# A change to a kernel

A Trainium2 kernel in raw Bass. Each change is traced through the code before it is run; then its result is given, and at the end why.

## The inputs

From the reference program:

~~~python
kernel_name = 'mk_seq_preln_d1_jaxref_r8_396c38'
~~~

The reference program's inputs, by name, type and shape:

~~~text
L0_attn_hidden_states: float32 [8, 256, 128]
L0_attn_gate_w: float32 [128, 8]
L0_attn_ln_w: float32 [8, 128]
L0_attn_w_up: float32 [8, 128, 512]
L0_attn_conv_w: float32 [8, 256, 4]
L0_attn_conv_b: float32 [8, 256]
L0_attn_q_w: float32 [8, 64, 4, 4]
L0_attn_k_w: float32 [8, 64, 4, 4]
L0_attn_v_w: float32 [8, 64, 4, 4]
L0_attn_ig_w: float32 [8, 768, 4]
L0_attn_ig_b: float32 [8, 4]
L0_attn_fg_w: float32 [8, 768, 4]
L0_attn_fg_b: float32 [8, 4]
L0_attn_on_w: float32 [8, 256]
L0_attn_skip_w: float32 [8, 256]
L0_attn_w_down: float32 [8, 256, 128]
L0_ffn_router_w: float32 [8, 128]
L0_ffn_w_gate: float32 [8, 128, 256]
L0_ffn_w_up: float32 [8, 128, 256]
L0_ffn_w_down: float32 [8, 256, 128]
~~~

## The kernel

This version passes the check below. Parts that the changes do not touch are left out, as marked.

~~~python
from contextlib import ExitStack
import concourse.bass as bass
from concourse import mybir
ALU = mybir.AluOpType
ACT = mybir.ActivationFunctionType
F32 = mybir.dt.float32
BF16 = mybir.dt.bfloat16
I32 = mybir.dt.int32
U32 = mybir.dt.uint32
AXX = mybir.AxisListType.X
P = 128
NTOK, D = 2048, 128
TT = NTOK // P
E, TOPK = 8, 2
I = 256
CH = I // P
NH, QB = 4, 4
DH = I // NH
NB = P // QB
TS = 256
HV = TS // P
NA = (TOPK * NTOK + E * (P - 1)) // P
NBIG = TOPK * NTOK // TS
NSM = NA - HV * NBIG
NT = NBIG + NSM
LAST = (NBIG - 1) * TS - (NBIG * TS + NSM * P)
DN = TT // 4
LNT = (NT, (TOPK * (NTOK - DN * P) + E * (P - 1)) // P)
FROM = (0, DN)
WAYS = (1, 4)
RG, RB, RY = 4, 4, 3
PAIRS = TOPK * NTOK
EPS = 1e-5
CELL_EPS = 1e-6
EXP_MAX = 85.0
assert LNT[1] <= NA <= P and P * 2 * TT == PAIRS and NSM == E - 1
WC, WZ, KQ, WV = 0, I, 2 * I, 3 * I
GX, GC = 4 * I, 4 * I + NH
CB, SK, ON = GC + CH * NH, GC + CH * NH + CH, GC + CH * NH + 2 * CH
IB = ON + CH
REC = IB + NH
K, CELL_QK = 7, 5
R2I, R2G, R2H, R2Y = 12, 2, 3, 4
N2 = LNT[1]
GATE, UP, DOWN, REC2 = 0, I, 2 * I, 2 * I + CH * D
def at_least(eng, sem, value):
    if not isinstance(value, int) or value > 0:
        eng.wait_ge(sem, value)
def program(nc, hidden, gate_w, ln_w, w_up, conv_w, conv_b, q_w, k_w, v_w, ig_w, ig_b, on_w,
            skip_w, w_down, router_w, f_gate, f_up, f_down, out):
    with ExitStack() as ctx:
        def sb(name, shape, dt=F32):
            return ctx.enter_context(nc.sbuf_tensor(name, shape, dt))
        def sem(name):
            return ctx.enter_context(nc.semaphore(name))
        psum = ctx.enter_context(nc.psum_tensor("psum", [P, 8, 512], F32))
        bank = [psum[:, i, :] for i in range(8)]
        xrows = nc.dram_tensor("xrows", [NTOK, D], F32, kind="Internal").ap()
        xslots = nc.dram_tensor("xslots", [N2 * P, D + 1], F32, kind="Internal").ap()
        yrows = [nc.dram_tensor(f"yrows{l}", [PAIRS + NA * P, D], F32, kind="Internal").ap() for l in range(2)]
# ... lines 61 to 134 left out
        wh = [sb(f"wh{l}", [P, TT, TOPK]) for l in range(2)]
        vs = sb("vs", [P, HV, I])
        h1 = sb("h1", [P, CH, TS])
        raw1 = vs[:].rearrange("p h n -> p (h n)")[0:64, :]
        raw2 = h1[:].rearrange("p c t -> p (c t)")[0:48, :]
        raw3 = sb("raw3", [64, P])
        gate = sb("gate", [P, E])
# ... lines 142 to 154 left out
        wbuf = blocks[:].rearrange("p m n -> p (m n)")
        rbuf = wbuf[:, 0:RB * REC].rearrange("p (b n) -> p b n", b=RB)
        wdbuf = wbuf[:, RB * REC:RB * (REC + CH * D)].rearrange("p (b c d) -> p b c d", b=RB, c=CH)
        xg = sb("xg", [P, RG, HV, D])
        yx = sb("yx", [P, RY, 2, TS])
        pre = sb("pre", [P, 2, CH, TS])
        def tiles(buf, n):
            return buf[:].rearrange("p a b -> p (a b)")[:, n * 2 * I * 2:(n + 1) * 2 * I * 2]\
                .rearrange("p (b c t) -> p b c t", b=2, c=CH)
        thc, thz = tiles(xn, 0), tiles(xn, 1)
        sq, hs = tiles(x1T, 0)[:, 0], tiles(x1T, 1)
        ca, zz, cask, prod = (tiles(wraw, n) for n in range(4))
        xin2 = blocks[:, 2 * E * CH:2 * E * CH + R2I, 0:D + 1]
        xT2, yb2 = (yx[:].rearrange("p b k t -> p (b k t)")[:, n * R2Y * P:(n + 1) * R2Y * P]
                    .rearrange("p (b t) -> p b t", t=P) for n in range(2))
        def rows(t, n):
            return t.rearrange("p b c t -> p (b c t)").rearrange("p (b t) -> p b t", t=n)
        th2, gg2, hh2 = (rows(t, I) for t in (thz, prod, hs))
        hT2 = xg[:].rearrange("p b h d -> p (b h d)").rearrange("p (b t) -> p b t", t=I)
        thd, ggd = (rows(t, 2 * I) for t in (thc, ca))
        hhd = [rows(t, 2 * I) for t in (zz, cask)]
        rows2 = rhs32[:, 0:(TT - DN) * (D + 1)].rearrange("p (i d) -> p i d", d=D + 1)
        wtmp = sb("wtmp", [P, DN, TOPK, E])
        wden = sb("wden", [P, DN, E])
        nig0 = sb("nig0", [P, HV, NH])
        nig = sb("nig", [P, HV, NH])
        eig = sb("eig", [P, HV, NH])
        negqk = sb("negqk", [P, HV, NH])
        nrm = sb("nrm", [P, HV, NH])
        nrm6 = sb("nrm6", [P, HV, NH])
        rn = sb("rn", [P, HV, NH])
        cc = sb("cc", [P, HV, NH])
        c2 = sb("c2", [P, HV, NH])
        var = sb("var", [P, HV * NH])
        c2v = sb("c2v", [P, HV, NH])
        c2ve = sb("c2ve", [P, HV, NH])
        rh = sb("rh", [P, HV, NH])
        ss = sb("ss", [P, HV, NH])
        s_x = [sem(f"x_loaded{c}") for c in range(4)]
        s_raw, s_gate, s_wraw, s_ib, s_late = (sem(n) for n in (
            "raw_loaded", "gate_loaded", "wup_loaded", "igb_loaded", "late_loaded"))
        s_pool = sem("pool_step")
        s_const = sem("consts_ready")
        s_dve = sem("dve_step")
# ... lines 199 to 220 left out
        s_cig = sem("cig_ready")
        s_pT, s_pV, s_pKQ, s_pWc, s_pWv = (sem(n) for n in ("mT_psum", "vT_psum", "kq_psum", "wc_psum", "wv_psum"))
        s_mT, s_vT, s_kq, s_wc, s_rec = (sem(n) for n in ("mT_copied", "vT_copied", "kq_copied", "wc_copied", "record_ready"))
        s_par2 = sem("params_in_record")
        s_gath = [[sem(f"gathered{l}{b}") for b in range(n)] for l, n in ((0, RG),)]
        s_scat = [[sem(f"scattered{l}{b}") for b in range(n)] for l, n in ((0, RY),)]
        s_wbuf = [[sem(f"weights_in{l}{b}") for b in range(n)] for l, n in ((0, RB),)]
        s_wdbuf = [sem(f"wdown_in{b}") for b in range(RB)]
        s_gi = [sem(f"gi_copied{l}") for l in range(1)]
        s_xtp = [sem(f"xT_psum{l}") for l in range(2)]
        s_xts = sem("xT2_copied")
        s_y = [sem(f"y_psum{l}") for l in range(2)]
        s_yb = sem("y2_copied")
        s_yx = sem("y_and_xT_copied")
        s_pc, s_v, s_z, s_a, s_ig, s_qk, s_vt = (sem(n) for n in (
            "conv_psum", "v_psum", "z_psum", "kqca_psum", "ig_psum", "qk_psum", "vT_tile_psum"))
        s_pre, s_thc, s_cask, s_thz, s_eig = (sem(n) for n in (
            "pre_ready", "tanh_conv", "skip_ready", "tanh_z", "exp_ig"))
        s_nig0, s_nig, s_cell, s_sq, s_var, s_c2ve, s_rh, s_ss = (sem(n) for n in (
            "nig0_ready", "nig_ready", "cell_step", "squares_ready", "var_ready", "c2ve_ready", "rstd_h", "scale_ready"))
        s_ca, s_prod, s_zz, s_vs, s_h1, s_hs = (sem(n) for n in (
            "ca_ready", "prod_ready", "zz_ready", "vs_ready", "h1_ready", "hs_ready"))
        s_g, s_thg, s_gg, s_hh, s_htp, s_hts = (sem(n) for n in (
            "gate_up_psum", "tanh_gate", "gated", "ffn_h", "hT_psum", "hT_copied"))
        s_fid, s_fill, s_slot, s_id1 = (sem(n) for n in ("fill_ids_ready", "slots_filled", "slots_ready", "pair_ids_ready"))
        s_disp, s_rows2 = sem("rows_dispatched"), sem("second_rows_copied")
        s_dg, s_dth, s_dgg, s_dhh, s_dy, s_dacc = (sem(n) for n in (
            "dense_gate_up", "dense_tanh", "dense_gated", "dense_h", "dense_y", "dense_added"))
        s_in2 = [sem(f"slot_rows_in{b}") for b in range(R2I)]
        s_scat2 = [sem(f"y2_scattered{b}") for b in range(R2Y)]
        s_yin = [[sem(f"ypair_loaded{l}{c}") for c in range(4)] for l in range(2)]
        s_out = sem("out_ready")
        s_st_out = sem("out_stored")
        out_v = out.rearrange("b s d -> (b s) d").rearrange("(p i) d -> p i d", i=TT)
        x_v = hidden.rearrange("b s d -> (b s) d").rearrange("(p i) d -> p i d", i=TT)
        Lp, Rp, Mp = bank[7][:, 0:TT * E], bank[7][:, 128:128 + (TT + 1) * E], bank[7][:, 288:288 + 3 * NA]
        Mp = bank[5][:, 0:3 * NA]
        PC, Z, A, YX = bank[0], bank[1], bank[6], bank[7]
        VP = [psum[:, 2 + 2 * b:4 + 2 * b, :] for b in range(2)]
        VC = [t[:, :, 0:I] for t in VP]
        VT = VC
        IG = [t[:, :, I:I + NH] for t in VP]
        QK = [t[:, :, I + 8:I + 8 + NH] for t in VP]
        Y, XT = YX[:, 0:TS], YX[:, TS:2 * TS]
# ... lines 265 to 268 left out
        def steps(eng, step, l, lag, head=1):
            w, n = WAYS[l], LNT[l]
            full = (n - w) // w
            for j in range(head * w):
                step(j // w, j % w)
            with eng.Fori(head, full) as u:
                for b in range(w):
                    step(u, b)
            for j in range(full * w, n + lag):
                step(j // w, j % w)
        def dense_set(n):
            return 1 if n >= CH * (E - 1) else n % 2
        def tile1(j):
            return 0 <= j < NT
        def halves(j):
            return HV if j < NBIG else 1
        def unit(j):
            return HV * j if j < NBIG else j + NBIG
        def first(buf, j):
            return buf[:, :, 0:halves(j) * P]
        def landed(j):
            return sum(16 * halves(i) for i in range(j % RG, j + 1, RG))
        def scattered(j):
            return sum(16 * halves(i) for i in range(j % RY, j + 1, RY)) if j >= 0 else 0
        def active(l, u, b, back=0):
            return not isinstance(u, int) or 0 <= WAYS[l] * u + b - back < LNT[l]
        def earlier(l, u, b, back):
            w = WAYS[l]
            return (u - (back - b + w - 1) // w, (b - back) % w)
        def quarter(c):
            return slice(c * TT // 4, (c + 1) * TT // 4)
        @block.sync
        def _(sp):
# ... lines 302 to 331 left out
            def load_expert(l, u, b, body):
                if active(l, u, b):
                    body(sp.value_load(expert[l][0:1, bass.ds(WAYS[l] * u + b, 1)], min_val=0, max_val=E - 1))
            def load1(j):
                if tile1(j):
                    b = j % RB
                    at_least(sp, s_ig, j - RB + 1)
                    at_least(sp, s_cask, j - RB + 1)
                    at_least(sp, s_h1, j - RB + 1)
                    e = sp.value_load(expert[0][0:1, j:j + 1], min_val=0, max_val=E - 1)
                    sp.dma_start(rbuf[:, b, :], rec[:, bass.ds(e, 1), :].rearrange("p a n -> p (a n)"))\
                        .then_inc(s_wbuf[0][b], 16)
            def load_down(j):
                if tile1(j):
                    b = j % RB
                    at_least(sp, s_y[0], j - RB + 1)
                    e = sp.value_load(expert[0][0:1, j:j + 1], min_val=0, max_val=E - 1)
                    sp.dma_start(wdbuf[:, b], wd1[:, bass.ds(e, 1), :, :].rearrange("p a c d -> p (a c) d"))\
                        .then_inc(s_wdbuf[b], 16)
# ... lines 351 to 353 left out
            def load_pairs(l):
                for b in range((RY, R2Y)[l]):
                    if l == 0:
                        sp.wait_ge(s_scat[0][b], max(scattered(j) for j in range(b, NT, RY)))
                    else:
                        sp.wait_ge(s_scat2[b], 16 * ((N2 - b + R2Y - 1) // R2Y))
                yv = yrows[l][0:PAIRS, :].rearrange("(p m) d -> p m d", p=P)
                for c in range(l, 4):
                    m = PAIRS // P // 4
                    sp.dma_start(ypair[:, c * m:(c + 1) * m, :], yv[:, c * m:(c + 1) * m, :])\
                        .then_inc(s_yin[l][c], 16)
            load_pairs(0)
            sp.wait_ge(s_disp, 16 * TOPK * (TT - DN))
            sp.wait_ge(s_late, 80)
            for j in range(N2):
# ... lines 369 to 382 left out
        def paired(eng):
            n = TT * TOPK
            eng.tensor_tensor(rhs[:, :, NA:2 * NA], rhs[:, :, 2 * NA:], pairno[:].unsqueeze(2).to_broadcast([P, n, NA]), ALU.mult)\
                .then_inc(s_paired, 1)
        def spread_blocks(m):
            n = E * CH
            nc.vector.tensor_tensor(
                blocks[:, m * n:(m + 1) * n, 0:P].rearrange("p m (n b) -> p m n b", b=QB),
                blockmask[:][:, None, :, None].to_broadcast([P, n, NB, QB]),
                qkvT[:, :, m * n:(m + 1) * n].rearrange("p b m -> p m b").unsqueeze(2).to_broadcast([P, n, NB, QB]),
                ALU.mult).then_inc(s_blk[m], 1)
            if m == 0:
                nc.vector.tensor_copy(blocks[:, 0:n, P:].rearrange("p (e c) h -> p e c h", c=CH),
                                igT[:].rearrange("p h (e s) -> p e s h", e=E)[:, :, CH:2 * CH, :]).then_inc(s_blk[m], 1)
        @block.gpsimd
        def _(pool):
            g = nc.gpsimd
            count = [0]
            def done(ins):
                count[0] += 1
                ins.then_inc(s_pool, 1)
                pool.wait_ge(s_pool, count[0])
            def select(t, pattern, base, cm, op=ALU.is_ge):
                done(g.affine_select(out=t, in_=t, compare_op=op, fill=0.0, base=base,
                                     pattern=pattern, channel_multiplier=cm))
# ... lines 408 to 416 left out
            def norms(k, cols, sem_out):
                done(g.tensor_tensor(rstd[:, k, cols], veps[:, k, cols], neghalf[:, cols], ALU.pow))
                g.tensor_tensor(shift[:, k, cols], nmean[:, cols], rstd[:, k, cols], ALU.mult).then_inc(sem_out, 1)
            for c in range(4):
                pool.wait_ge(s_veps[0], c + 1)
                norms(0, quarter(c), s_rstd[0])
            done(g.memset(headmask[:], 1.0))
# ... lines 424 to 441 left out
            g.iota(tilecut[:], pattern=[[P, NTOK // P]], base=0, channel_multiplier=0, **small)
            g.iota(tileno[:], pattern=[[1, LNT[1] + 1]], base=0, channel_multiplier=0, **small)
            g.iota(iota_p[:], pattern=[[1, P]], base=0, channel_multiplier=0, **small)
            g.iota(iota_a[:], pattern=[[1, NA]], base=0, channel_multiplier=0, **small)
            g.iota(part[:], pattern=[[0, 1]], base=0, channel_multiplier=1, **small)
            g.iota(pairno[:], pattern=[[1, TT * TOPK]], base=0, channel_multiplier=0, **small)
            done(g.iota(spare[:], pattern=[[P, NA]], base=PAIRS, channel_multiplier=1, **small))
            g.iota(fid[:], pattern=[[P, N2]], base=PAIRS, channel_multiplier=1).then_inc(s_fid, 1)
            for k in range(TOPK):
                g.iota(pid[:, k, :], pattern=[[TOPK, TT]], base=k, channel_multiplier=TOPK * TT).then_inc(s_id1, 1)
            g.memset(cmpj[:], 0.0).then_inc(s_const, 1)
            pool.wait_ge(s_parT, 1)
            pool.wait_ge(s_wraw, 16)
            at = 3 * E * CH
            def fold(e):
                w = parT[:, at + e:at + e + 1]
                g.tensor_scalar(wraw[:, e, 0:I], wraw[:, e, 0:I], w, None, ALU.mult).then_inc(s_wl, 1)
                if e >= 2:
                    pool.wait_ge(s_pV, e - 1)
                g.tensor_copy(cig[:, e % 2].rearrange("p c n -> p (c n)")[:, P:P + CH * NH].rearrange("p (c h) -> p c h", c=CH),
                              igT[:, :, 6 * e + 2 * CH:6 * e + 3 * CH].rearrange("p h c -> p c h")).then_inc(s_cig, 1)
            for e in range(2):
                fold(e)
            pool.wait_ge(s_vepsn, 1)
            norms(1, slice(0, TT), s_rstdn)
            pool.wait_ge(s_rstdn, 1)
            def renormed(i):
                return g.tensor_scalar(xn[:, i, :], x[:, i, :], rstd[:, 1, i:i + 1], shift[:, 1, i:i + 1], ALU.mult, ALU.add)
# ... lines 470 to 475 left out
            def gather1(j):
                if not tile1(j):
                    return
                b = j % RG
                at_least(pool, s_xtp[0], j - RG + 1)
                for h in range(halves(j)):
                    g.indirect_dma_start(
                        xg[:, b, h, :], None, xrows,
                        bass.IndirectOffsetOnAxis(ap=gidx[0][:, unit(j) + h:unit(j) + h + 1], axis=0)).then_inc(s_gath[0][b], 16)
            def scatter1(j):
                if not tile1(j):
                    return
                b = j % RY
                pool.wait_ge(s_yx, j + 5)
                for h in range(halves(j)):
                    g.indirect_dma_start(
                        yrows[0], bass.IndirectOffsetOnAxis(ap=sidx[0][:, unit(j) + h:unit(j) + h + 1], axis=0),
                        yx[:, (j + 2) % RY, 0, h * D:(h + 1) * D], None).then_inc(s_scat[0][b], 16)
            pool.wait_ge(s_rows[0], 16)
            pool.wait_ge(s_gi[0], 1)
            for j in range(RG):
                gather1(j)
            pool.wait_ge(s_idx[0], 1)
            for s in range(NT + 2):
                if tile1(s):
                    pool.wait_ge(s_c2ve, s + 1)
                    at_least(pool, s_ss, s)
                    n = halves(s)
                    g.tensor_tensor(rh[:, 0:n], c2ve[:, 0:n], neghalf[:, 0:n * NH].rearrange("p (h k) -> p h k", h=n),
                                    ALU.pow).then_inc(s_rh, 1)
                scatter1(s - 2)
                gather1(s + RG)
            def second_rows(c):
                pool.wait_ge(s_x1[1], c + 1)
                g.tensor_copy(rows2[:, (c - 1) * DN:c * DN, 0:D], x1[:, quarter(c), 0:D]).then_inc(s_rows2, 1)
            for c in range(4):
                pool.wait_ge(s_veps[1], c + 1)
                norms(0, quarter(c), s_rstd[1])
                if c == 1:
                    pool.wait_ge(s_perm[0], 1)
                if c >= 2:
                    second_rows(c - 1)
            second_rows(3)
            pool.wait_ge(s_rows2, 3)
            pool.wait_ge(s_fill, 32)
            pool.wait_ge(s_id1, TOPK + 2)
            pool.wait_ge(s_slot, 1)
            for k in range(TOPK):
                for i in range(DN, TT):
                    c = TOPK * i + k
                    g.indirect_dma_start(
                        xslots, bass.IndirectOffsetOnAxis(ap=slotu[:, c:c + 1], axis=0),
                        (rows2[:, i - DN, :] if k else x1[:, i, :]), None).then_inc(s_disp, 16)
            for j in range(N2):
                pool.wait_ge(s_yb, j + 1)
                pool.wait_ge(s_in2[j % R2I], 16 * (j // R2I + 1))
                g.indirect_dma_start(
                    yrows[1], bass.IndirectOffsetOnAxis(ap=xin2[:, j % R2I, D:D + 1].bitcast(U32), axis=0),
                    yb2[:, j % R2Y, :], None).then_inc(s_scat2[j % R2Y], 16)
        @block.scalar
        def _(act):
            a = nc.scalar
            r = E * CH
            for m, w in enumerate((q_w, k_w, v_w)):
                act.dma_start(raw1[m * r:(m + 1) * r, :], w.rearrange("e (c n) o b -> (e c) (n o b)", c=CH)).then_inc(s_raw, 16)
            act.dma_start(raw1[3 * r:4 * r, :], conv_w.rearrange("e (c p) k -> (e c) (p k)", c=CH)).then_inc(s_raw, 16)
            act.dma_start(raw2, ig_w.rearrange("e (s p) h -> (e s) (p h)", p=P)).then_inc(s_raw, 16)
            def normed(l, src, c):
                act.wait_ge(s_rstd[l], c + 1)
                if l == 0:
                    act.wait_ge(s_x[c], 16)
                for i in range(c * TT // 4, (c + 1) * TT // 4):
                    ins = a.activation(x1[:, i, 0:D], src[:, i, :], ACT.Identity, bias=shift[:, 0, i:i + 1], scale=rstd[:, 0, i:i + 1])
                ins.then_inc(s_x1[l], 1)
            def transposed(l, q):
                act.wait_ge(s_x1T[l], q + 1)
                a.activation(x1T[:, quarter(q), :].rearrange("p i t -> p (i t)"), bank[5 + q % 2][:, :],
                             ACT.Copy).then_inc(s_x1Tc[l], 1)
# ... lines 554 to 565 left out
            act.wait_ge(s_ib, 16)
            for m, (col, scale) in enumerate(((CB, 1.0), (ON, 1.0), (SK, 0.5))):
                a.activation(rec[:, :, col:col + CH], parT[:, m * r:(m + 1) * r].rearrange("p (e c) -> p e c", c=CH),
                             ACT.Copy, scale=scale).then_inc(s_par2, 1)
            def prepare1(e):
# ... lines 571 to 575 left out
                for c in range(CH):
                    at = 3 * r + e * CH + c
                    a.activation(mTs[:, p, c, :], bank[0][:, c * P:(c + 1) * P], ACT.Copy,
                                 scale=qkvT[:, 3, at:at + 1]).then_inc(s_mT, 1)
                act.wait_ge(s_pV, e + 1)
                a.activation(vT[:, p].rearrange("p c t -> p (c t)"), bank[1][:, 0:CH * (P + NH)], ACT.Copy).then_inc(s_vT, 1)
# ... lines 582 to 585 left out
            def prepare2(e):
                act.wait_ge(s_pWc, e + 1)
                a.activation(rec[:, e, WC:WC + I], bank[3][:, 0:I], ACT.Copy).then_inc(s_wc, 1)
                act.wait_ge(s_pWv, e + 1)
                a.activation(rec[:, e, WV:WV + I].rearrange("p (c n) -> p c n", c=CH),
                             bank[4][:, 0:CH * (P + NH)].rearrange("p (c n) -> p c n", c=CH)[:, :, 0:P], ACT.Copy)
                a.activation(rec[:, e, GX:GX + NH], bank[4][:, P:P + NH], ACT.Copy).then_inc(s_rec, 1)
            for e in range(E):
# ... lines 594 to 601 left out
                    ins.then_inc(s_xn, 1)
                if e == 3:
                    act.wait_ge(s_top[0], 1)
                    a.activation(ex[:, :, 0], den[:, :, 0], ACT.Exp).then_inc(s_ex[0], 1)
            prepare2(E - 1)
            def loop1(s):
                def active1(k):
                    return tile1(s + k)
                if active1(0):
                    b, r = s % 2, s % RB
                    act.wait_ge(s_z, s + 1)
                    at_least(act, s_zz, s - 1)
                    a.activation(first(thz[:, b], s), first(Z.rearrange("p (c t) -> p c t", c=CH), s), ACT.Tanh, scale=0.5).then_inc(s_thz, 1)
                    act.wait_ge(s_ca, CH * (s + 1))
                    at_least(act, s_h1, s - 1)
                    for c in range(CH):
                        ins = a.activation(cask[:, b, c, 0:halves(s) * P], ca[:, b, c, 0:halves(s) * P], ACT.Copy, scale=rbuf[:, r, SK + c:SK + c + 1])
                    ins.then_inc(s_cask, 1)
                    act.wait_ge(s_ig, s + 1)
                    act.wait_ge(s_nig0, s + 1)
                    at_least(act, s_var, s)
                    a.activation(sq[:, 0:halves(s), :], VC[b][:, 0:halves(s)], ACT.Square,
                                 scale=DH ** -0.5).then_inc(s_sq, 1)
                    act.wait_ge(s_nig, s + 1)
                    at_least(act, s_cell, K * (s - 1) + 1)
                    a.activation(eig[:, 0:halves(s)], nig[:, 0:halves(s)], ACT.Exp).then_inc(s_eig, 1)
                if active1(1):
                    j = s + 1
                    b, r = j % 2, j % RB
                    act.wait_ge(s_pc, j + 1)
                    act.wait_ge(s_wbuf[0][r], 16 * (j // RB + 1))
                    at_least(act, s_ca, CH * (j - 1))
                    for c in range(CH):
                        a.activation(pre[:, b, c, 0:halves(j) * P], PC[:, c * TS:c * TS + halves(j) * P], ACT.Identity,
                                     bias=rbuf[:, r, CB + c:CB + c + 1]).then_inc(s_pre, 1)
                    act.wait_ge(s_pre, CH * j + CH)
                    a.activation(first(thc[:, b], j), first(pre[:, b], j), ACT.Tanh, scale=0.5).then_inc(s_thc, 1)
                if active1(-2):
                    at_least(act, s_scat[0][(s - 2) % RY], scattered(s - 2 - RY))
                if active1(2):
                    act.wait_ge(s_xtp[0], s + 3)
                    at_least(act, s_z, s)
                    at_least(act, s_v, s)
                if active1(-2) and active1(2):
                    a.activation(yx[:, s % RY].rearrange("p k t -> p (k t)"), YX, ACT.Copy).then_inc(s_yx, 1)
                elif active1(2):
# ... lines 648 to 654 left out
            act.wait_ge(s_perm[0], 1)
            for k, ids in enumerate((x1[:, DN:, D:D + 1], rows2[:, :, D:D + 1])):
                a.activation(ids.bitcast(I32), pid[:, k, DN:].unsqueeze(2), ACT.Copy).then_inc(s_id1, 1)
            for c in range(4):
                normed(1, xres, c)
                transposed(1, c)
            act.wait_ge(s_top[1], 1)
            a.activation(ex[:], den[:], ACT.Exp, scale=-1.0).then_inc(s_ex[1], 1)
            def dense_tanh(n):
                p = dense_set(n)
                act.wait_ge(s_dg, n + 1)
                at_least(act, s_dgg, n - 1)
                a.activation(thd[:, n % 2], GUd[p][0], ACT.Tanh, scale=0.5).then_inc(s_dth, 1)
# ... lines 668 to 695 left out
        def _(pe):
# ... lines 697 to 699 left out
            def route_transposes(l, q):
                pe.wait_ge(s_x1[l], q + 1)
                if q >= 2:
                    pe.wait_ge(s_x1Tc[l], q - 1)
                for i in range(4):
                    ins = t.transpose(bank[5 + q % 2][:, i * P:(i + 1) * P], x1[:, 4 * q + i, 0:D], ident[:])
                ins.then_inc(s_x1T[l], 1)
            def route_logits(l, q, w):
                pe.wait_ge(s_x1Tc[l], q + 1)
                for i in range(4 * q, 4 * q + 4):
                    ins = t.matmul(Lp[:, i * E:(i + 1) * E], x1T[:, i, :], w, start=True, stop=True)
                ins.then_inc(s_lg[l], 1)
            def param_transposes():
                pe.wait_ge(s_raw, 16 * 10)
                for b in range(QB):
                    t.transpose(bank[0][:, b * 64:(b + 1) * 64], raw1[:, b:4 * P:4], ident[0:64, 0:64])
                for h in range(NH):
                    t.transpose(bank[1][:, h * 48:(h + 1) * 48], raw2[:, h:4 * P:4], ident[0:48, 0:48])
                t.transpose(bank[2][:, 0:64], raw3[:], ident[0:64, 0:64]).then_inc(s_parp, 1)
            def route_rank(l):
                pe.wait_ge(s_picked[l], 1)
                pe.wait_ge(s_const, 1)
                pk = picked[:].rearrange("p i e -> p (i e)")
                t.matmul(Rp[:, FROM[l] * E:], lower[:], pk[:, FROM[l] * E:], start=True, stop=False, skip_group_check=True)
                for i in range(FROM[l], TT):
                    n = TT - i
                    ins = t.matmul(Rp[:, (i + 1) * E:].rearrange("p (n e) -> p n e", e=E), ones[:],
                                   picked[:, i:i + 1, :].to_broadcast([P, n, E]), start=False, stop=(i == TT - 1),
                                   skip_group_check=True)
                ins.then_inc(s_rank[l], 1)
            def route_perm(l):
                n = TT * TOPK
                pe.wait_ge(s_paired, l + 1)
                for c in range(n):
                    if c % 8 == 0:
                        pe.wait_ge(s_hot[l], c // 8 + 1)
                    ins = t.matmul(Mp, onehot[:, c, :], rhs[:, c, :], start=(c == 0), stop=(c == n - 1))
                ins.then_inc(s_perm[l], 1)
# ... lines 738 to 802 left out
            def keep_clock(n, dst, moving):
                for _ in range(n):
                    t.matmul(dst, ident[:], moving, start=True, stop=True)
            keep_clock(7, A, wd1[:, 0:2].rearrange("p e c d -> p (e c d)"))
            def in_transposes(l, u, b, dst):
                n = 1
                pe.wait_ge(s_gath[l][b], 16 * n * (u + 1))
                for h in range(n):
                    ins = t.transpose(dst[:, h * P:(h + 1) * P], xg2[:, b * n + h, :], ident[:])
                ins.then_inc(s_xtp[l], 1)
            def down(k, kb, l, dst):
                for c in range(CH):
                    ins = t.matmul(dst[:, 0:D], hh2[:, kb, c, :], r2buf[:, kb, DOWN + c * D:DOWN + (c + 1) * D],
                                   start=(c == 0), stop=(c == CH - 1))
                ins.then_inc(s_y[l], 1)
            def project(dst, j, col, src, c):
                n = halves(j) * P
                return t.matmul(dst[:, c * TS:c * TS + n], rbuf[:, j % RB, col + c * P:col + (c + 1) * P], src[:, 0:n],
                                start=True, stop=True)
            def xin(j):
                return yx[:, (j - 2) % RY, 1, :]
            def loop1(s):
                b, r = s % 2, s % RB
                if tile1(s):
# ... lines 827 to 834 left out
                    for h in range(halves(s)):
                        ins = t.matmul(VP[b][:, h, 0:I + NH], xin(s)[:, h * P:(h + 1) * P],
                                       rbuf[:, r, WV:WV + I + NH], start=True, stop=False, skip_group_check=True)
                    ins.then_inc(s_v, 1)
                    for h in range(halves(s)):
                        for c in range(CH):
                            ins = t.matmul(IG[b][:, h, :], ca[:, b, c, h * P:(h + 1) * P],
                                           rbuf[:, r, GC + c * NH:GC + (c + 1) * NH],
                                           start=False, stop=(c == CH - 1), skip_group_check=True)
                    ins.then_inc(s_ig, 1)
                if tile1(s + 1):
                    j = s + 1
# ... lines 847 to 852 left out
                if tile1(s - 1):
                    pe.wait_ge(s_vs, s)
                    for c in range(CH):
                        for h in range(halves(s - 1)):
                            ins = t.transpose(VT[1 - b][:, c, h * P:(h + 1) * P], vs[:, h, c * P:(c + 1) * P], ident[:])
                    ins.then_inc(s_vt, 1)
                if tile1(s):
                    pe.wait_ge(s_prod, s + 1)
# ... lines 861 to 891 left out
            def dense_in(n):
                e, c, p = n // CH, n % CH, dense_set(n)
                at_least(pe, s_dhh, n if n >= CH * E - 2 else n - 1)
                for g, col in enumerate((GATE, UP)):
                    ins = t.matmul(GUd[p][g], rec2[:, e, col + c * P:col + (c + 1) * P],
                                   x1T[:, 0:DN, :].rearrange("p i t -> p (i t)"), start=True, stop=True)
                ins.then_inc(s_dg, 1)
            def dense_down(e):
                pe.wait_ge(s_dhh, CH * (e + 1))
                at_least(pe, s_dacc, e - 1)
                for i in range(DN):
                    for c in range(CH):
                        ins = t.matmul(Yd[e % 2][:, i, :], hhd[e % 2][:, c, i * P:(i + 1) * P],
                                       rec2[:, e, DOWN + c * D:DOWN + (c + 1) * D], start=(c == 0), stop=(c == CH - 1))
                ins.then_inc(s_dy, 1)
# ... lines 907 to 964 left out
        def _(dve):
            v = nc.vector
            count = [0]
            def done(ins):
                count[0] += 1
                ins.then_inc(s_dve, 1)
                dve.wait_ge(s_dve, count[0])
            def wide(ap, shape):
                return ap.to_broadcast(shape)
            def stats(src, cols):
                for i in cols:
                    ins = v.bn_stats(bn[:, i, :], src[:, i, :])
                done(ins)
                for i in cols:
                    ins = v.bn_aggr(mv[:, i, :], bn[:, i, :])
                return ins
            def experts(l):
                spans = ((ends[0:1, 1, 0], 0, LNT[1]),) if l else ((bigs[0:1, 1], 0, NBIG), (smalls[0:1, 1], NBIG, NSM))
                n = LNT[l]
                for upper, at, m in spans:
                    ins = v.tensor_tensor(cmpj[:, at:at + m], wide(upper.unsqueeze(1), [1, m, E]),
                                          wide(tileno[0:1, 0:m].unsqueeze(2), [1, m, E]), ALU.is_le)
                done(ins)
                done(v.tensor_reduce(ej[:, 0:n], cmpj[:, 0:n], AXX, ALU.add))
                v.tensor_scalar(expert[l][:, 0:n], ej[:, 0:n], float(E - 1), None, ALU.min).then_inc(s_exp[l], 1)
            def gates(l):
                dve.wait_ge(s_ex[l], 1)
# ... lines 992 to 1004 left out
            def route(l):
# ... lines 1006 to 1019 left out
                else:
                    v.tensor_scalar(den[:], top[:], -EXP_MAX, None, ALU.max).then_inc(s_top[1], 1)
                if l == 0:
                    for e in range(E // 2, E):
# ... lines 1024 to 1039 left out
                else:
                    done(v.tensor_scalar(bigs[:], ends[:, :, 1], float(NBIG), None, ALU.min))
                    done(v.scalar_tensor_tensor(smalls[:], bigs[:], -float(HV), ends[:, :, 0], ALU.mult, ALU.add))
                    v.tensor_scalar(bigbase[:], bigs[:, 0], float(TS), None, ALU.mult)
                    v.tensor_scalar(eighth[:], smalls[:, 0], float(NSM), float(LAST), ALU.is_equal, ALU.mult)
                    v.tensor_scalar(smallbase[:], smalls[:, 0], float(P), float(NBIG * TS), ALU.mult, ALU.add)
                    done(v.tensor_tensor(bigrows[:], bigs[:, 1], bigs[:, 0], ALU.subtract))
                    done(v.scalar_tensor_tensor(jump[:], bigs[:, 1], -float(TS), smallbase[:], ALU.mult, ALU.add))
                    v.tensor_scalar(bigrows[:], bigrows[:], float(TS), None, ALU.mult)
                    done(v.tensor_tensor(jump[:], jump[:], eighth[:], ALU.add))
                    done(v.tensor_tensor(inbig[:], ranks, wide(bigrows[:].unsqueeze(1), row), ALU.is_ge))
# ... lines 1051 to 1058 left out
                done(v.tensor_copy(sloti[:], slot[:]))
                v.tensor_scalar(loi[:], sloti[:], P - 1, None, ALU.bitwise_and)
                done(v.tensor_scalar(hii[:], sloti[:], 7, None, ALU.logical_shift_right))
                v.tensor_copy(lof[:], loi[:])
                done(v.tensor_copy(hif[:], hii[:]))
# ... lines 1064 to 1068 left out
                if l == 0:
                    paired(v)
                v.tensor_scalar(rhs[:, :, 0:NA], used, part[:, 0:1], None, ALU.mult)
                for c in range(n):
                    ins = v.tensor_scalar(onehot[:, c, :], iota_p[:], lof[:, c:c + 1], None, ALU.is_equal)
                    if c % 8 == 7:
                        ins.then_inc(s_hot[l], 1)
# ... lines 1076 to 1080 left out
                done(v.tensor_copy(pairi[:], pairf[:]))
                ins = v.tensor_scalar(gidx[l][:], pairi[:], 1, None, ALU.logical_shift_right)
                ins.then_inc(s_gi[0], 1)
                done(v.tensor_tensor(unused[:], spare[:], unused[:], ALU.subtract))
                v.tensor_tensor(sidx[l][:], pairf[:], unused[:], ALU.add).then_inc(s_idx[l], 1)
                gates(l)
            def moments(l, src, c):
                done(stats(src, range(c * TT // 4, (c + 1) * TT // 4)))
                v.tensor_scalar(veps[:, 0, quarter(c)], mv[:, quarter(c), 1], EPS, None, ALU.add)
                v.tensor_scalar(nmean[:, quarter(c)], mv[:, quarter(c), 0], -1.0, None, ALU.mult).then_inc(s_veps[l], 1)
            for c in range(4):
                dve.wait_ge(s_x[c], 16)
# ... lines 1093 to 1098 left out
            def fold_z(e):
                at = 3 * E * CH + e
                v.tensor_scalar(rec[:, e, WZ:WZ + I], wraw[:, e, I:2 * I], parT[:, at:at + 1], None, ALU.mult).then_inc(s_wz, 1)
            dve.wait_ge(s_wraw, 16)
            for e in range(E // 2):
                fold_z(e)
            dve.wait_ge(s_const, 1)
            route(0)
            dve.wait_ge(s_xn, 2)
            for i in range(TT):
                ins = v.scalar_tensor_tensor(xres[:, i, :], x1[:, i, 0:D], wsum[:, i:i + 1], x[:, i, :], ALU.mult, ALU.add)
            done(ins)
            def loop1(s):
                b, r = s % 2, s % RB
                up, back, ahead = tile1(s), tile1(s - 1), tile1(s + 1)
                kb, kr, nb = (s - 1) % 2, (s - 1) % RB, (s + 1) % 2
                n, kn = halves(s), halves(s - 1)
                base = K * s
                if up:
                    dve.wait_ge(s_a, s + 1)
                    at_least(dve, s_qk, s - 1)
                    v.tensor_tensor(first(prod[:, b], s), first(A.rearrange("p (c t) -> p c t", c=CH), s), first(ca[:, b], s), ALU.mult).then_inc(s_prod, 1)
                if back:
                    dve.wait_ge(s_rh, s)
                    v.tensor_tensor(ss[:, 0:kn], cc[:, 0:kn], rh[:, 0:kn], ALU.mult).then_inc(s_ss, 1)
                if up:
                    dve.wait_ge(s_thz, s + 1)
                    at_least(dve, s_hs, s - 1)
                    v.scalar_tensor_tensor(first(zz[:, b], s), first(thz[:, b], s), 1.0, first(Z.rearrange("p (c t) -> p c t", c=CH), s),
                                           ALU.add, ALU.mult)\
                        .then_inc(s_zz, 1)
                if back:
                    dve.wait_ge(s_ss, s)
                    at_least(dve, s_vt, s - 1)
                    v.tensor_tensor(vs[:, 0:kn].rearrange("p h (k d) -> p h k d", d=DH),
                                    VC[kb][:, 0:kn].rearrange("p h (k d) -> p h k d", d=DH),
                                    ss[:, 0:kn].unsqueeze(3).to_broadcast([P, kn, NH, DH]), ALU.mult).then_inc(s_vs, 1)
                if up:
                    dve.wait_ge(s_ig, s + 1)
                    v.scalar_tensor_tensor(nig0[:, 0:n], IG[b][:, 0:n], -1.0, rbuf[:, r, IB:IB + NH].unsqueeze(1).to_broadcast([P, n, NH]),
                                           ALU.mult, ALU.subtract).then_inc(s_nig0, 1)
                    dve.wait_ge(s_nig0, s + 1)
                    at_least(dve, s_eig, s)
                    v.tensor_scalar(nig[:, 0:n], nig0[:, 0:n], EXP_MAX, None, ALU.min).then_inc(s_nig, 1)
                    dve.wait_ge(s_sq, s + 1)
                    v.tensor_reduce(var[:, 0:n * NH], sq[:, 0:n, :].rearrange("p h t -> p (h t)").rearrange("p (k d) -> p k d", d=DH), AXX, ALU.add)\
                        .then_inc(s_var, 1)
                    dve.wait_ge(s_qk, s + 1)
                    dve.wait_ge(s_eig, s + 1)
                    v.scalar_tensor_tensor(negqk[:, 0:n], QK[nb][:, 0:n], -1.0, eig[:, 0:n], ALU.mult, ALU.max).then_inc(s_cell, 1)
                    dve.wait_ge(s_cell, base + 1)
                    v.tensor_tensor(nrm[:, 0:n], negqk[:, 0:n], QK[nb][:, 0:n], ALU.max).then_inc(s_cell, 1)
                    dve.wait_ge(s_cell, base + 2)
                    v.tensor_scalar(nrm6[:, 0:n], nrm[:, 0:n], CELL_EPS, None, ALU.add).then_inc(s_cell, 1)
                    dve.wait_ge(s_cell, base + 3)
                    v.reciprocal(rn[:, 0:n], nrm6[:, 0:n]).then_inc(s_cell, 1)
                    dve.wait_ge(s_cell, base + 4)
                    v.tensor_tensor(cc[:, 0:n], QK[nb][:, 0:n], rn[:, 0:n], ALU.mult).then_inc(s_cell, 1)
                    dve.wait_ge(s_cell, base + CELL_QK)
                    v.tensor_tensor(c2[:, 0:n], cc[:, 0:n], cc[:, 0:n], ALU.mult).then_inc(s_cell, 1)
                if ahead:
                    dve.wait_ge(s_thc, s + 2)
                    at_least(dve, s_ig, s)
                    at_least(dve, s_cask, s)
                    ca_chunk(nb, 0, halves(s + 1) * P)
                if up:
                    dve.wait_ge(s_cell, base + 6)
                    dve.wait_ge(s_var, s + 1)
                    v.tensor_tensor(c2v[:, 0:n], var[:, 0:n * NH].rearrange("p (h k) -> p h k", h=n), c2[:, 0:n], ALU.mult).then_inc(s_cell, 1)
                if ahead:
                    ca_chunk(nb, 1, halves(s + 1) * P)
                if up:
                    dve.wait_ge(s_cell, base + 7)
                    v.tensor_scalar(c2ve[:, 0:n], c2v[:, 0:n], EPS, None, ALU.add).then_inc(s_c2ve, 1)
                if back:
                    dve.wait_ge(s_vt, s)
                    dve.wait_ge(s_cask, s)
                    for c in range(CH):
                        ins = v.scalar_tensor_tensor(h1[:, c, 0:kn * P], VT[kb][:, c, 0:kn * P], rbuf[:, kr, ON + c:ON + c + 1],
                                                     cask[:, kb, c, 0:kn * P], ALU.mult, ALU.add)
                    ins.then_inc(s_h1, 1)
                    dve.wait_ge(s_h1, s)
                    at_least(dve, s_y[0], s - 2)
                    v.tensor_tensor(first(hs[:, kb], s - 1), first(h1[:], s - 1), first(zz[:, kb], s - 1), ALU.mult).then_inc(s_hs, 1)
            def ca_chunk(b, c, n):
                return v.scalar_tensor_tensor(ca[:, b, c, 0:n], thc[:, b, c, 0:n], 1.0, pre[:, b, c, 0:n], ALU.add, ALU.mult).then_inc(s_ca, 1)
            for s in range(-1, NT + 1):
                loop1(s)
            def combine(l, c):
                cols = range(c * TT // 4, (c + 1) * TT // 4)
                dve.wait_ge(s_yin[l][c], 16)
                for k in range(TOPK):
                    for i in cols:
                        ins = v.scalar_tensor_tensor(xres[:, i, :], ypair[:, TOPK * i + k, :], wh[l][:, i, k:k + 1], xres[:, i, :], ALU.mult, ALU.add)
                    if k == 0:
                        done(ins)
                return ins, cols
            for c in range(4):
                done(combine(0, c)[0])
                moments(1, xres, c)
            route(1)
            def dense_hidden(n):
                e, c, p = n // CH, n % CH, dense_set(n)
                dve.wait_ge(s_dth, n + 1)
                v.scalar_tensor_tensor(ggd[:, n % 2], thd[:, n % 2], 1.0, GUd[p][0], ALU.add, ALU.mult).then_inc(s_dgg, 1)
                dve.wait_ge(s_dgg, n + 1)
                at_least(dve, s_dy, e - 1)
                v.tensor_tensor(hhd[e % 2][:, c], GUd[p][1], ggd[:, n % 2], ALU.mult).then_inc(s_dhh, 1)
            def dense_add(e):
                dve.wait_ge(s_dy, e + 1)
                at_least(dve, s_dacc, e)
                for i in range(DN):
                    ins = v.scalar_tensor_tensor(xres[:, i, :], Yd[e % 2][:, i, :], wden[:, i, e:e + 1], xres[:, i, :], ALU.mult, ALU.add)
                ins.then_inc(s_dacc, 1)
            def tile_hidden(j):
                b = j % R2G
                dve.wait_ge(s_thg, j + 1)
                v.scalar_tensor_tensor(gg2[:, b], th2[:, b], 1.0, GU2[b][:, 0:I], ALU.add, ALU.mult).then_inc(s_gg, 1)
                dve.wait_ge(s_gg, j + 1)
                at_least(dve, s_htp, j - R2H + 1)
                v.tensor_tensor(hh2[:, j % R2H], GU2[b][:, I:2 * I], gg2[:, b], ALU.mult).then_inc(s_hh, 1)
            dense_hidden(0)
            dense_hidden(1)
            gates(1)
            done(v.tensor_tensor(wtmp[:], pick[:, 0:DN], wide(wh[1][:, 0:DN, :].unsqueeze(3), [P, DN, TOPK, E]), ALU.mult))
            done(v.tensor_tensor(wden[:], wtmp[:, :, 0, :], wtmp[:, :, 1, :], ALU.add))
            for e in range(1, E):
                dense_hidden(CH * e)
                dense_add(e - 1)
                if e < E - 1:
                    dense_hidden(CH * e + 1)
                if e == 1:
                    experts(1)
            for j in range(N2):
                tile_hidden(j)
                if j == 0:
                    dense_hidden(CH * E - 1)
                if j == 2:
                    dense_add(E - 1)
            for c in range(1, 4):
                combine(1, c)[0].then_inc(s_out, 1)
_INS = ["hidden_states", "gate_w", "ln_w", "w_up", "conv_w", "conv_b", "q_w", "k_w", "v_w", "ig_w", "ig_b",
        "on_w", "skip_w", "w_down"]
_FFN = ["router_w", "w_gate", "w_up", "w_down"]
def kernel(**inputs):
    import numpy as _np
    import concourse.bacc as _bacc
    from concourse import mybir as _mybir
    from concourse.bass_utils import run_bass_kernel_spmd as _run
    nc = _bacc.Bacc("TRN2", target_bir_lowering=False, num_devices=1)
    arrays, args = {}, []
    for name in ["L0_attn_" + n for n in _INS] + ["L0_ffn_" + n for n in _FFN]:
        a = _np.ascontiguousarray(inputs[name])
        arrays[f"in_{name}"] = a
        args.append(nc.dram_tensor(f"in_{name}", a.shape, _mybir.dt.from_np(a.dtype), kind="ExternalInput").ap())
    args.append(nc.dram_tensor("out_0", inputs["L0_attn_hidden_states"].shape, _mybir.dt.float32, kind="ExternalOutput").ap())
# ... lines 1255 to 1257 left out
~~~

## The check

Each version is built for the chip and then run in the instruction-level simulator with its race detector on. The run must end, and the outputs must be finite and agree with the reference within bounds. A version can fail by a data race, a semaphore race, a deadlock, NaN or inf, wrong values, a read of memory that it has not written, or a refusal by the build. The simulator fills memory that was never written with NaN and refuses most reads of bytes that still belong to an earlier tile.

## Change 1, to the kernel above

~~~diff
--- before.py
+++ after.py
@@ -33,6 +33,7 @@
 EPS = 1e-5
 CELL_EPS = 1e-6
 EXP_MAX = 85.0
+EIG_MAX = 8.2e36
 assert LNT[1] <= NA <= P and P * 2 * TT == PAIRS and NSM == E - 1
 WC, WZ, KQ, WV = 0, I, 2 * I, 3 * I
 GX, GC = 4 * I, 4 * I + NH
@@ -177,7 +178,6 @@
         wtmp = sb("wtmp", [P, DN, TOPK, E])
         wden = sb("wden", [P, DN, E])
         nig0 = sb("nig0", [P, HV, NH])
-        nig = sb("nig", [P, HV, NH])
         eig = sb("eig", [P, HV, NH])
         negqk = sb("negqk", [P, HV, NH])
         nrm = sb("nrm", [P, HV, NH])
@@ -236,8 +236,8 @@
             "conv_psum", "v_psum", "z_psum", "kqca_psum", "ig_psum", "qk_psum", "vT_tile_psum"))
         s_pre, s_thc, s_cask, s_thz, s_eig = (sem(n) for n in (
             "pre_ready", "tanh_conv", "skip_ready", "tanh_z", "exp_ig"))
-        s_nig0, s_nig, s_cell, s_sq, s_var, s_c2ve, s_rh, s_ss = (sem(n) for n in (
-            "nig0_ready", "nig_ready", "cell_step", "squares_ready", "var_ready", "c2ve_ready", "rstd_h", "scale_ready"))
+        s_nig0, s_cell, s_sq, s_var, s_c2ve, s_rh, s_ss = (sem(n) for n in (
+            "nig0_ready", "cell_step", "squares_ready", "var_ready", "c2ve_ready", "rstd_h", "scale_ready"))
         s_ca, s_prod, s_zz, s_vs, s_h1, s_hs = (sem(n) for n in (
             "ca_ready", "prod_ready", "zz_ready", "vs_ready", "h1_ready", "hs_ready"))
         s_g, s_thg, s_gg, s_hh, s_htp, s_hts = (sem(n) for n in (
@@ -617,14 +617,13 @@
                     for c in range(CH):
                         ins = a.activation(cask[:, b, c, 0:halves(s) * P], ca[:, b, c, 0:halves(s) * P], ACT.Copy, scale=rbuf[:, r, SK + c:SK + c + 1])
                     ins.then_inc(s_cask, 1)
-                    act.wait_ge(s_ig, s + 1)
-                    act.wait_ge(s_nig0, s + 1)
+                    act.wait_ge(s_v, s + 1)
                     at_least(act, s_var, s)
                     a.activation(sq[:, 0:halves(s), :], VC[b][:, 0:halves(s)], ACT.Square,
                                  scale=DH ** -0.5).then_inc(s_sq, 1)
-                    act.wait_ge(s_nig, s + 1)
+                    act.wait_ge(s_nig0, s + 1)
                     at_least(act, s_cell, K * (s - 1) + 1)
-                    a.activation(eig[:, 0:halves(s)], nig[:, 0:halves(s)], ACT.Exp).then_inc(s_eig, 1)
+                    a.activation(eig[:, 0:halves(s)], nig0[:, 0:halves(s)], ACT.Exp).then_inc(s_eig, 1)
                 if active1(1):
                     j = s + 1
                     b, r = j % 2, j % RB
@@ -1118,16 +1117,14 @@
                     dve.wait_ge(s_a, s + 1)
                     at_least(dve, s_qk, s - 1)
                     v.tensor_tensor(first(prod[:, b], s), first(A.rearrange("p (c t) -> p c t", c=CH), s), first(ca[:, b], s), ALU.mult).then_inc(s_prod, 1)
-                if back:
-                    dve.wait_ge(s_rh, s)
-                    v.tensor_tensor(ss[:, 0:kn], cc[:, 0:kn], rh[:, 0:kn], ALU.mult).then_inc(s_ss, 1)
-                if up:
                     dve.wait_ge(s_thz, s + 1)
                     at_least(dve, s_hs, s - 1)
                     v.scalar_tensor_tensor(first(zz[:, b], s), first(thz[:, b], s), 1.0, first(Z.rearrange("p (c t) -> p c t", c=CH), s),
                                            ALU.add, ALU.mult)\
                         .then_inc(s_zz, 1)
                 if back:
+                    dve.wait_ge(s_rh, s)
+                    v.tensor_tensor(ss[:, 0:kn], cc[:, 0:kn], rh[:, 0:kn], ALU.mult).then_inc(s_ss, 1)
                     dve.wait_ge(s_ss, s)
                     at_least(dve, s_vt, s - 1)
                     v.tensor_tensor(vs[:, 0:kn].rearrange("p h (k d) -> p h k d", d=DH),
@@ -1135,19 +1132,31 @@
                                     ss[:, 0:kn].unsqueeze(3).to_broadcast([P, kn, NH, DH]), ALU.mult).then_inc(s_vs, 1)
                 if up:
                     dve.wait_ge(s_ig, s + 1)
+                    at_least(dve, s_eig, s)
                     v.scalar_tensor_tensor(nig0[:, 0:n], IG[b][:, 0:n], -1.0, rbuf[:, r, IB:IB + NH].unsqueeze(1).to_broadcast([P, n, NH]),
                                            ALU.mult, ALU.subtract).then_inc(s_nig0, 1)
-                    dve.wait_ge(s_nig0, s + 1)
-                    at_least(dve, s_eig, s)
-                    v.tensor_scalar(nig[:, 0:n], nig0[:, 0:n], EXP_MAX, None, ALU.min).then_inc(s_nig, 1)
                     dve.wait_ge(s_sq, s + 1)
                     v.tensor_reduce(var[:, 0:n * NH], sq[:, 0:n, :].rearrange("p h t -> p (h t)").rearrange("p (k d) -> p k d", d=DH), AXX, ALU.add)\
                         .then_inc(s_var, 1)
+                if back:
+                    dve.wait_ge(s_vt, s)
+                    dve.wait_ge(s_cask, s)
+                    for c in range(CH):
+                        ins = v.scalar_tensor_tensor(h1[:, c, 0:kn * P], VT[kb][:, c, 0:kn * P], rbuf[:, kr, ON + c:ON + c + 1],
+                                                     cask[:, kb, c, 0:kn * P], ALU.mult, ALU.add)
+                    ins.then_inc(s_h1, 1)
+                if ahead:
+                    dve.wait_ge(s_thc, s + 2)
+                    at_least(dve, s_ig, s)
+                    at_least(dve, s_cask, s)
+                    for c in range(CH):
+                        ca_chunk(nb, c, halves(s + 1) * P)
+                if up:
                     dve.wait_ge(s_qk, s + 1)
                     dve.wait_ge(s_eig, s + 1)
                     v.scalar_tensor_tensor(negqk[:, 0:n], QK[nb][:, 0:n], -1.0, eig[:, 0:n], ALU.mult, ALU.max).then_inc(s_cell, 1)
                     dve.wait_ge(s_cell, base + 1)
-                    v.tensor_tensor(nrm[:, 0:n], negqk[:, 0:n], QK[nb][:, 0:n], ALU.max).then_inc(s_cell, 1)
+                    v.scalar_tensor_tensor(nrm[:, 0:n], negqk[:, 0:n], EIG_MAX, QK[nb][:, 0:n], ALU.min, ALU.max).then_inc(s_cell, 1)
                     dve.wait_ge(s_cell, base + 2)
                     v.tensor_scalar(nrm6[:, 0:n], nrm[:, 0:n], CELL_EPS, None, ALU.add).then_inc(s_cell, 1)
                     dve.wait_ge(s_cell, base + 3)
@@ -1156,27 +1165,12 @@
                     v.tensor_tensor(cc[:, 0:n], QK[nb][:, 0:n], rn[:, 0:n], ALU.mult).then_inc(s_cell, 1)
                     dve.wait_ge(s_cell, base + CELL_QK)
                     v.tensor_tensor(c2[:, 0:n], cc[:, 0:n], cc[:, 0:n], ALU.mult).then_inc(s_cell, 1)
-                if ahead:
-                    dve.wait_ge(s_thc, s + 2)
-                    at_least(dve, s_ig, s)
-                    at_least(dve, s_cask, s)
-                    ca_chunk(nb, 0, halves(s + 1) * P)
-                if up:
                     dve.wait_ge(s_cell, base + 6)
                     dve.wait_ge(s_var, s + 1)
                     v.tensor_tensor(c2v[:, 0:n], var[:, 0:n * NH].rearrange("p (h k) -> p h k", h=n), c2[:, 0:n], ALU.mult).then_inc(s_cell, 1)
-                if ahead:
-                    ca_chunk(nb, 1, halves(s + 1) * P)
-                if up:
-                    dve.wait_ge(s_cell, base + 7)
+                    dve.wait_ge(s_cell, base + K)
                     v.tensor_scalar(c2ve[:, 0:n], c2v[:, 0:n], EPS, None, ALU.add).then_inc(s_c2ve, 1)
                 if back:
-                    dve.wait_ge(s_vt, s)
-                    dve.wait_ge(s_cask, s)
-                    for c in range(CH):
-                        ins = v.scalar_tensor_tensor(h1[:, c, 0:kn * P], VT[kb][:, c, 0:kn * P], rbuf[:, kr, ON + c:ON + c + 1],
-                                                     cask[:, kb, c, 0:kn * P], ALU.mult, ALU.add)
-                    ins.then_inc(s_h1, 1)
                     dve.wait_ge(s_h1, s)
                     at_least(dve, s_y[0], s - 2)
                     v.tensor_tensor(first(hs[:, kb], s - 1), first(h1[:], s - 1), first(zz[:, kb], s - 1), ALU.mult).then_inc(s_hs, 1)
~~~

### Trace

**Step 1. Hunks in order.**
- A constant `EIG_MAX = 8.2e36` is added.
- Buffer `nig` and semaphore `s_nig` are removed.
- ACT: the Square on `VC[b]` waits for `s_v >= s+1` in place of `s_ig >= s+1` and `s_nig0 >= s+1`. The Exp reads `nig0` after `s_nig0 >= s+1`.
- DVE: `zz` moves before `ss`.
- DVE: `nig0` gains `at_least(dve, s_eig, s)`, and the min by `EXP_MAX` goes.
- DVE: the `h1` block (reads `VT[kb]`) and both `ca_chunk` calls move ahead of the `s_qk` wait.
- DVE: `nrm` becomes min by `EIG_MAX`, then max with `QK[nb]`. `c2v` and `c2ve` follow with the same `s_cell` values (`K` is 7). `hs` stays last.

**Step 2. The removed names.** `nig` was written by the removed `tensor_scalar` and read by the Exp, which now reads `nig0`. `s_nig` was incremented by that `tensor_scalar` and awaited by ACT only, in the printed lines. Both sides leave together. `EIG_MAX` is defined at module level.

**Step 3. Exp on `nig0`.** Who writes the bytes? DVE does, with `.then_inc(s_nig0, 1)`, and ACT waits for `s+1`. At s=0 that is 1, at s=10 it is 11. Could the next write overtake the Exp read? `at_least(dve, s_eig, s)` stands in front of the write, and at s=10 it asks for ten Exps done, so tiles 0 to 9 have been read. The `eig` overwrite keeps `at_least(act, s_cell, K * (s - 1) + 1)`, which is the previous `negqk`. Ordered.

**Step 4. Values without the clamp.** Formerly exp(min(x, 85)) is about 8.2e36; now exp(x) is cut by `EIG_MAX` after the max with -qk. The result agrees unless |qk| passes 8.2e36. If x exceeded about 88.7 the Exp would give inf in `eig` on the way, though the min makes `nrm` finite. Gate preactivations of that size are not indicated by anything printed. `nrm` has one PSUM operand, `QK[nb]`, and one SBUF operand, so the form is legal for VectorE.

**Step 5. Square after `s_v`.** PE issues, for tile s:
`t.matmul(VP[b][:, h, 0:I + NH], ...)` then `ins.then_inc(s_v, 1)`, and next
`t.matmul(IG[b][:, h, :], ca[:, b, c, ...])` then `ins.then_inc(s_ig, 1)`.
`VP[0]` is banks 2 and 3, `VP[1]` is banks 4 and 5. `VC[b]` is columns 0:256 and `IG[b]` is columns 256:260 of those very banks. For s=0 a tile has two halves, so V writes banks 2 and 3, `s_v` becomes 1, and four IG matmuls follow into banks 2 and 3.

ACT for s=0 waits `s_z >= 1`, `s_ca >= 2`, finishes `cask`, then `s_v >= 1`, and starts `a.activation(sq..., VC[b]...)` on banks 2 and 3. Does anything hold it until IG finishes? `s_z`, `s_ca` and `s_v` do not follow the IG matmuls of tile s, and `s_var >= s` concerns tile s-1. `s_cask` is ACT's own. The removed `act.wait_ge(s_ig, s + 1)` was the edge. Could PE instead wait for the Square before IG? The printed PE lines between `s_v` and the IG loop contain no wait. So PE writes columns 256:260 of banks 2 and 3 while ACT reads columns 0:256 of the same banks in all partitions, unordered. The bytes are disjoint, but the Trainium skill's PSUM page says that guarding goes by bank and quadrant: a TensorE write with a ScalarE read there collides even at disjoint columns, and readers get wrong data.

**Step 6. Square against `nig0`.** DVE waits `s_ig >= s+1` and reads `IG[b]`, again banks 2 and 3 at s=0. ACT's Square no longer waits for `s_nig0`, and DVE waits for `s_sq` only after `nig0`. So the two reads are also unordered. The same page counts ScalarE read against VectorE read on one bank as a collision. At s=1 both engines meet in banks 4 and 5, and so on to the last tile, where only one half is used.

**Step 7. `h1` ahead of `s_qk`.** At s=1, `kb` = 0 and `nb` = 0. `h1` reads `VT[0]`, banks 2 and 3, after `s_vt >= 1`. `QK[nb]` for tile 1 lies in the same banks at columns 264:268. PE goes on after the VT transposes with `pe.wait_ge(s_prod, s + 1)`, and `prod` came early in the DVE step. The QK matmuls themselves are left out. Could a hidden wait there order them after this `h1`? In the passing order DVE waited `s_qk >= s+1` before incrementing `s_h1` for tile s-1, so a PE wait for that `s_h1` before QK would have stalled the passing kernel. No such wait can exist. The matmuls can write these banks while DVE reads them: a third unordered pair.

**Step 8. Could the new order stall?** At s=1, `ca_chunk` waits `s_thc >= 3`, from ACT's `active1(1)` part after the Exp of tile 1. That Exp needs `s_nig0 >= 2` and `s_cell >= 1`, both earlier on DVE. The conv of tile 2 is on PE before the `s_prod` wait; lines 847 to 852 are left out and not guessed at. `h1` needs `s_vt >= 1`, which follows `s_vs`, issued earlier. No cycle is visible. At s=-1 only `ahead` holds, with `s_thc >= 1`; at s=NT only `back` holds.

**Step 9. Remaining hazards.** `ca[:, nb]` is overwritten after `s_ig >= s` and `s_cask >= s`, as before. `zz` keeps `s_thz` and `s_hs`. Does the VT transpose of tile s overwrite `VC[b]` under the Square? It waits for `s_vs`, which follows `ss`, `rh`, `c2ve`, `var` and `sq`, so the bytes are safe. `rbuf` reloading waits on `s_h1`, and `nig0` of the same tile lies earlier on DVE. These close.

**Step 10. Weighing.** The bytes stay ordered, but three engine pairs lose their bank ordering: PE IG against the Square, Square against `nig0`, and `h1` against PE QK. The first is met at tile 0 on every trip, since no wait stands between `s_v` and the IG matmuls. The inf of step 4 ranks below. The forecast is a PSUM bank conflict, reported as a data race.

Verdict before the run: it fails with a data race (chance of passing: 10 in 100).

### Result

The version failed with a data race.

~~~text
PsumBankConflict: PSUM bank conflict (core 0): Activation READ(psum) and the earlier PE WRITE(psum) both use PSUM bank 2, partitions 0-31, and nothing orders them: the earlier instruction is PE instruction #207 and engine Activation is only synchronized with PE instructions through #205.
Prior Instruction I-3195 :  PE Matmult out=[dt.float32@psum_set+1280:[[4096, 128], [1, 4]]] in=[dt.float32@blocks_set+1032:[[6336, 128], [1, 4]], dt.float32@wraw_set+256:[[4096, 128], [1, 128]]] start_tensor_calc=False stop_tensor_calc=True tile_size=(128, 128) tile_position=(0, 0) 
Current Instruction I-1896 : ACT Activation wait:S[v_psum]>=1 out=[dt.float32@x1T_set:[[2048, 128], [1, 512]]] in=[dt.float32@psum_set+1024:[[4096, 128], [512, 2], [1, 256]], 0, 0.125, 0] func=ActivationFunctionType.Square  update:S[squares_ready]++1
~~~

## Why change 1 failed

Another version passed the same check. Against the failing version (the hunks that bear on the fault; 6 others are left out):

~~~diff
--- before.py
+++ after.py
@@ -617,13 +620,14 @@
                     for c in range(CH):
                         ins = a.activation(cask[:, b, c, 0:halves(s) * P], ca[:, b, c, 0:halves(s) * P], ACT.Copy, scale=rbuf[:, r, SK + c:SK + c + 1])
                     ins.then_inc(s_cask, 1)
-                    act.wait_ge(s_v, s + 1)
+                    act.wait_ge(s_ig, s + 1)
+                    act.wait_ge(s_nig0, s + 1)
                     at_least(act, s_var, s)
                     a.activation(sq[:, 0:halves(s), :], VC[b][:, 0:halves(s)], ACT.Square,
                                  scale=DH ** -0.5).then_inc(s_sq, 1)
-                    act.wait_ge(s_nig0, s + 1)
+                    act.wait_ge(s_nig, s + 1)
                     at_least(act, s_cell, K * (s - 1) + 1)
-                    a.activation(eig[:, 0:halves(s)], nig0[:, 0:halves(s)], ACT.Exp).then_inc(s_eig, 1)
+                    a.activation(eig[:, 0:halves(s)], nig[:, 0:halves(s)], ACT.Exp).then_inc(s_eig, 1)
                 if active1(1):
                     j = s + 1
                     b, r = j % 2, j % RB
@@ -1132,31 +1138,19 @@
                                     ss[:, 0:kn].unsqueeze(3).to_broadcast([P, kn, NH, DH]), ALU.mult).then_inc(s_vs, 1)
                 if up:
                     dve.wait_ge(s_ig, s + 1)
-                    at_least(dve, s_eig, s)
                     v.scalar_tensor_tensor(nig0[:, 0:n], IG[b][:, 0:n], -1.0, rbuf[:, r, IB:IB + NH].unsqueeze(1).to_broadcast([P, n, NH]),
                                            ALU.mult, ALU.subtract).then_inc(s_nig0, 1)
+                    dve.wait_ge(s_nig0, s + 1)
+                    at_least(dve, s_eig, s)
+                    v.tensor_scalar(nig[:, 0:n], nig0[:, 0:n], EXP_MAX, None, ALU.min).then_inc(s_nig, 1)
                     dve.wait_ge(s_sq, s + 1)
                     v.tensor_reduce(var[:, 0:n * NH], sq[:, 0:n, :].rearrange("p h t -> p (h t)").rearrange("p (k d) -> p k d", d=DH), AXX, ALU.add)\
                         .then_inc(s_var, 1)
-                if back:
-                    dve.wait_ge(s_vt, s)
-                    dve.wait_ge(s_cask, s)
-                    for c in range(CH):
-                        ins = v.scalar_tensor_tensor(h1[:, c, 0:kn * P], VT[kb][:, c, 0:kn * P], rbuf[:, kr, ON + c:ON + c + 1],
-                                                     cask[:, kb, c, 0:kn * P], ALU.mult, ALU.add)
-                    ins.then_inc(s_h1, 1)
-                if ahead:
-                    dve.wait_ge(s_thc, s + 2)
-                    at_least(dve, s_ig, s)
-                    at_least(dve, s_cask, s)
-                    for c in range(CH):
-                        ca_chunk(nb, c, halves(s + 1) * P)
-                if up:
                     dve.wait_ge(s_qk, s + 1)
                     dve.wait_ge(s_eig, s + 1)
                     v.scalar_tensor_tensor(negqk[:, 0:n], QK[nb][:, 0:n], -1.0, eig[:, 0:n], ALU.mult, ALU.max).then_inc(s_cell, 1)
                     dve.wait_ge(s_cell, base + 1)
-                    v.scalar_tensor_tensor(nrm[:, 0:n], negqk[:, 0:n], EIG_MAX, QK[nb][:, 0:n], ALU.min, ALU.max).then_inc(s_cell, 1)
+                    v.tensor_tensor(nrm[:, 0:n], negqk[:, 0:n], QK[nb][:, 0:n], ALU.max).then_inc(s_cell, 1)
                     dve.wait_ge(s_cell, base + 2)
                     v.tensor_scalar(nrm6[:, 0:n], nrm[:, 0:n], CELL_EPS, None, ALU.add).then_inc(s_cell, 1)
                     dve.wait_ge(s_cell, base + 3)
@@ -1165,12 +1159,27 @@
                     v.tensor_tensor(cc[:, 0:n], QK[nb][:, 0:n], rn[:, 0:n], ALU.mult).then_inc(s_cell, 1)
                     dve.wait_ge(s_cell, base + CELL_QK)
                     v.tensor_tensor(c2[:, 0:n], cc[:, 0:n], cc[:, 0:n], ALU.mult).then_inc(s_cell, 1)
+                if ahead:
+                    dve.wait_ge(s_thc, s + 2)
+                    at_least(dve, s_ig, s)
+                    at_least(dve, s_cask, s)
+                    ca_chunk(nb, 0, halves(s + 1) * P)
+                if up:
                     dve.wait_ge(s_cell, base + 6)
                     dve.wait_ge(s_var, s + 1)
                     v.tensor_tensor(c2v[:, 0:n], var[:, 0:n * NH].rearrange("p (h k) -> p h k", h=n), c2[:, 0:n], ALU.mult).then_inc(s_cell, 1)
-                    dve.wait_ge(s_cell, base + K)
+                if ahead:
+                    ca_chunk(nb, 1, halves(s + 1) * P)
+                if up:
+                    dve.wait_ge(s_cell, base + 7)
                     v.tensor_scalar(c2ve[:, 0:n], c2v[:, 0:n], EPS, None, ALU.add).then_inc(s_c2ve, 1)
                 if back:
+                    dve.wait_ge(s_vt, s)
+                    dve.wait_ge(s_cask, s)
+                    for c in range(CH):
+                        ins = v.scalar_tensor_tensor(h1[:, c, 0:kn * P], VT[kb][:, c, 0:kn * P], rbuf[:, kr, ON + c:ON + c + 1],
+                                                     cask[:, kb, c, 0:kn * P], ALU.mult, ALU.add)
+                    ins.then_inc(s_h1, 1)
                     dve.wait_ge(s_h1, s)
                     at_least(dve, s_y[0], s - 2)
                     v.tensor_tensor(first(hs[:, kb], s - 1), first(h1[:], s - 1), first(zz[:, kb], s - 1), ALU.mult).then_inc(s_hs, 1)
~~~

In the failing version the only wait on PE placed at ACT's Square is `act.wait_ge(s_v, s + 1)`; the `s_var` wait beside it concerns earlier tiles. PE attaches `s_v` to the last V matmul of the tile and then issues the `IG[b]` matmuls with `start=False`.

The message fits tile 0. `psum_set+1280` is 2·512+256, so bank 2, column 256. `blocks_set+1032` is `GC` (1028) plus 4, so c=1. With two V matmuls followed by IG c=0 and c=1 for h=0, #207 is that last one and #205 likely the V matmul that raises `s_v`. The Square reads `psum_set+1024`, 256 columns in each of banks 2 and 3. The bytes are disjoint, but the bank is shared.

The repair's `act.wait_ge(s_ig, s + 1)` places the Square after all IG matmuls of the tile. `act.wait_ge(s_nig0, s + 1)` also places it after DVE's read of `IG[b]`. Both stand in the passing kernel, and both are real orderings, so the fault is cured rather than silenced.

The deciding rule, that two engines must be ordered per bank and quadrant whatever the columns, comes from the PSUM skill page and the message. That page measures a TensorE write against a ScalarE read, disjoint columns included, as an error with wrong data, so overlap on a chip would do harm.

The trace in hindsight. The forecast was right, and step 5 decided it: the bank, the engines and the missing `s_ig` edge are those of the message.

The result settles only step 5. The pair in step 6, Square against the `nig0` read, follows from printed lines but was not reported; the restored `s_nig0` wait orders it. Step 7, `h1` against the QK matmuls, rests on left-out PE lines and an inference from the old order; it was not reported either. The passing version does not have it, since `h1` again follows `dve.wait_ge(s_qk, s + 1)`. Step 8's view that no cycle exists also leans on left-out lines; not run to the end. The inf doubt of step 4 stays open.

To carry over. When a wait before a PSUM read is replaced by an earlier semaphore of the same producer, list the matmuls issued after that increment and check whether any still writes the reader's bank, even in other columns.
